# A change to a kernel

A Trainium2 kernel in raw Bass. Each change is traced through the code before it is run; then its result is given, and at the end why.

## The inputs

From the reference program:

~~~python
kernel_name = 'mk_xattn_ffn_d1_seqx_r8_11b690'
~~~

The reference program's inputs, by name, type and shape:

~~~text
x: float32 [64, 128, 128]
ctx_1024: float32 [64, 77, 128]
L0_xattn_Wk: float32 [128, 128]
L0_xattn_Wv: float32 [128, 128]
L0_xattn_bv: float32 [128]
L0_xattn_Wq: float32 [128, 128]
L0_xattn_bq: float32 [128]
L0_xattn_Wo: float32 [128, 128]
L0_xattn_bo: float32 [128]
L0_ffn_w1s: float32 [128, 512]
L0_ffn_w2s: float32 [128, 512]
L0_ffn_w3s: float32 [512, 128]
L0_ffn_W1: float32 [8, 128, 512]
L0_ffn_W2: float32 [8, 128, 512]
L0_ffn_W3: float32 [8, 512, 128]
L0_ffn_Wg: float32 [128, 8]
~~~

## The kernel

This version passes the check below. Parts that the changes do not touch are left out, as marked.

~~~python
from collections import namedtuple
from contextlib import ExitStack
import numpy as np
import concourse.bass as bass
from concourse import mybir
F32 = mybir.dt.float32
F32R = mybir.dt.float32r
BF16 = mybir.dt.bfloat16
I32 = mybir.dt.int32
ALU = mybir.AluOpType
ACT = mybir.ActivationFunctionType
AX = mybir.AxisListType
P = 128
B, K, D = 64, 77, 128
G = 4
NG = B // G
E, F = 8, 512
NK = F // P
TOK = B * P
R = 2 * P
TILES = (TOK + E * (R - 1)) // R
ROW = 2 * D + 1
PAD_TILES = TOK // R + 1
LIST_TILES = E * PAD_TILES + 1
RING = 6
STAGES = 4
LATE = 4
EPS = 1e-5
SCALE = 1.0 / float(np.sqrt(np.float32(D)))
KC = K + E
VC = D + E
SC = K + 1
UP_BANKS = ((0, 4), (2, 3))
T_BANKS = (7, 1)
LAST_BANKS = (1, 5, 6, 7)
NOWHERE = 4 * TOK
QUOTA = (0,) * 2 + (4,) * 10 + (3,) * 4
HALVES = (2,) * 4 + (1,) * 8 + (0,) * 4
Step = namedtuple("Step", "n lap slot")
def step(h, off, ring):
    lap, slot = divmod(off, ring)
    return Step(h * ring + off, h + lap, slot)
def later_than(s, k):
    return not isinstance(s.n, int) or s.n >= k
def chunks(i):
    first = sum(QUOTA[:i])
    return range(first, first + QUOTA[i])
def halves(i):
    first = sum(HALVES[:i])
    return range(first, first + HALVES[i])
def is_late(g):
    return g >= NG - LATE
def xattn_moe(nc, x, ctx_t, keys_in, values_in, w1s, w2s, w3s, W1, W2, W3, out):
    x_v = x.rearrange("b p d -> p b d")
    out_v = out.rearrange("b p d -> p b d")
    out_rows = out.rearrange("b p d -> (b p) d")
    rows = nc.dram_tensor("token_rows", (LIST_TILES * R, ROW), F32).ap()
    with ExitStack() as stack:
        def sb(name, shape, dt=F32):
            return stack.enter_context(nc.sbuf_tensor(name, shape, dt))
        def sem(name):
            return stack.enter_context(nc.semaphore(name))
        bank = [stack.enter_context(nc.psum_tensor(f"bank{i}", [P, 512], F32)) for i in range(6)]
        xy = stack.enter_context(nc.psum_tensor("xy", [P, 1024], F32))
        bank += [xy[:, 0:512], xy[:, 512:1024]]
        w12 = sb("w12", [P, (E + 1) * 4 * F], F32R)
        w3 = sb("w3", [P, (E + 1) * NK * D])
        res = sb("res", [P, B, D])
        parts_s = sb("parts_s", [P, 4 * G * P], F32R)
        shi = [parts_s[:, i * G * P:(i + 1) * G * P] for i in (0, 1)]
# ... lines 71 to 94 left out
        spare = sb("spare", [1, E])
        iota_t = sb("iota_t", [1, TILES])
        te_f = sb("te_f", [1, TILES])
        to_f = sb("to_f", [1, TILES])
        te = sb("te", [1, TILES], I32)
        to = sb("to", [1, TILES], I32)
        with ExitStack() as early:
            def eb(name, shape, dt=F32):
                return early.enter_context(nc.sbuf_tensor(name, shape, dt))
            raw = [eb(f"raw{i}", [P, F]) for i in range(2)]
            cxT = [eb(f"cxT{i}", [P, G * K]) for i in range(2)]
            kT = eb("kT", [P, G * KC])
            pr = eb("pr", [P, G * SC])
            prT = eb("prT", [P, G * P])
            vb = eb("vb", [P, G * VC])
            fold_k = eb("fold_k", [P, P])
            fold_v = eb("fold_v", [P, VC])
            keys_s = eb("keys_s", [P, 2 * P + 2 + E])
            values_s = eb("values_s", [P, 2 * P + VC + 2 * SC])
            center = eb("center", [P, P])
            qsum = eb("qsum", [P, 1])
            qcol = eb("qcol", [P, 1])
            neghalf = eb("neghalf", [P, G])
            weight = eb("weight", [P, E])
            st1 = [eb(f"st1_{i}", [P, G, 3]) for i in range(2)]
            ve1 = [eb(f"ve1_{i}", [P, G]) for i in range(2)]
            rs1 = [eb(f"rs1_{i}", [P, G]) for i in range(2)]
            nt1 = [eb(f"nt1_{i}", [P, G]) for i in range(2)]
            nb1 = [eb(f"nb1_{i}", [P, G]) for i in range(2)]
            std1 = [eb(f"std1_{i}", [P, G]) for i in range(4)]
            st2 = [eb(f"st2_{i}", [P, G, 3]) for i in range(2)]
            ve2 = [eb(f"ve2_{i}", [P, G]) for i in range(2)]
            rs2 = [eb(f"rs2_{i}", [P, G]) for i in range(2)]
            nmx = eb("nmx", [P, G])
            rsm = [eb(f"rsm{i}", [P, G]) for i in range(2)]
            lgx = [eb(f"lgx{i}", [P, G, E]) for i in range(2)]
            lgw = eb("lgw", [P, G, E])
            lg = eb("lg", [P, G, E])
            best = eb("best", [P, G])
            is_best = eb("is_best", [P, G, E])
            win = eb("win", [P, G])
            warm = eb("warm", [P, 1])
            at_row = eb("at_row", [P, G, E])
            pos_f = eb("pos_f", [P, G])
            pos = [eb(f"pos{i}", [P, G], I32) for i in range(4)]
            stage = [eb(f"stage{i}", [P, G * ROW]) for i in range(STAGES)]
        w12_t = [sb(f"w12_t{i}", [P, 4 * F], F32R) for i in range(2)]
        ws_raw = sg[1][:, 0:2 * F]
        tcmp = xn[0][0:1, 0:TILES * E].rearrange("p (c e) -> p c e", e=E)
        tskip = xn[1][0:1, 0:TILES * E].rearrange("p (c e) -> p c e", e=E)
        spent = res[:, :, :].rearrange("p b d -> p (b d)")
        w3_t = [spent[:, i * F:(i + 1) * F] for i in range(2)]
        row_in = [spent[:, 2 * F + i * 2 * ROW:2 * F + (i + 1) * 2 * ROW].rearrange("p (j c) -> p j c", j=2)
                  for i in range(RING)]
        y_part = spent[:, 0:LATE * G * D]
        row_out = [t[:, i * R:(i + 1) * R] for t in row_buf for i in range(RING // 3)]
        ge = sge
        gg = [sg[1][:, i * NK * R:(i + 1) * NK * R] for i in range(2)]
        wk_s, wq_s = keys_s[:, 0:P], keys_s[:, P:2 * P]
        bcol, wg = keys_s[:, 2 * P:2 * P + 2], keys_s[:, 2 * P + 2:]
        wo_s, wv_s, woT = values_s[:, 0:P], values_s[:, P:2 * P], values_s[:, 2 * P:2 * P + VC]
        bv_pad, bo_pad = values_s[:, 2 * P + VC:2 * P + VC + SC], values_s[:, 2 * P + VC + SC:]
        names = """keys_loaded values_loaded wshared_loaded w3_loaded w3s_loaded
        pool_consts consts center_ready
        wgc_ps wgc_sb fold_k_ps qsum_ready qcol_ready fold_k_sb wog_ps wog_sb fold_v_ps fold_v_sb kconst_ready vconst_ready
        wsplit_hi wsplit_lo half_split half_hi
        stats1 ve1_ready rs1_ready nt1_ready nb1_ready std1_ready xn_ready xnT_ps xnT_sb kT_ps kT_sb v_ps v_sb
        scores_ps nmax_ready lgx_ready exp_done rsum_ready prT_ps prT_sb att_ps res_ready stats2 ve2_ready rstd2
        lg_step xy_read choice onehot ranks_ps ranks_read pos_summed pos_ready counted
        n2_ready n2T_ps hi_ready lo_ready gate_ps up_ps gelu_done inner_ready down_ps acc_ready
        id_staged zero_acc lists_full pads_ready tiles_ready padded
        xT_ps x_hi x_ready w12_copied w3_copied r_up_ps r_gelu r_inner r_down_ps r_out
        y_read_last y_read_first last_based first_based last_down last_out y_stored
        act_passed dve_passed pool_passed""".split()
        S = {n: sem(n) for n in names}
        T = namedtuple("Sems", names)(**S)
        x_loaded = [sem(f"x_loaded{i}") for i in range(2)]
        cx_loaded = [sem(f"cx_loaded{i}") for i in range(2)]
        raw_loaded = [sem(f"raw_loaded{i}") for i in range(2)]
        listed = [sem(f"listed{i}") for i in range(STAGES)]
        tile_loaded = [sem(f"tile_loaded{i}") for i in range(RING)]
        scattered = [sem(f"scattered{i}") for i in range(RING)]
        def b4(ap, w=D):
            return ap.rearrange("p (g d) -> p g d", g=G)
        def group(g):
            return slice(g * G, (g + 1) * G)
        def pair(g, q):
            return res[:, g * G + 2 * q:g * G + 2 * q + 2, :].rearrange("p b d -> p d b")
        def staged(g):
            return stage[g % STAGES][:, :].rearrange("p (g c) -> p g c", g=G)
        def laps(g, ring):
            return g // ring + 1
        def tile(h, off):
            return step(h, off, RING)
        def t_ahead(t, k):
            lap, slot = divmod(t.slot + k, RING)
            return Step(t.n + k, t.lap + lap, slot)
        def t_has(s, k):
            return s is None or 0 <= s + k < TILES
        first = RING + 2
        loops = (TILES - 2 - first) // RING
        def run_routed(eng, slot):
            for s in range(-1, first):
                slot(step(0, s, RING), s)
            with eng.Fori(0, loops) as h:
                for u in range(RING):
                    slot(tile(h, first + u), None)
            for s in range(first + loops * RING, TILES):
                slot(tile(0, s), s)
        def carry(eng, passed):
            eng.sem_inc(passed, 1)
        block = stack.enter_context(nc.Block())
        @block.sync
        def _(sp):
            def load_x(g):
                if g >= 2:
                    sp.wait_ge(T.stats1, g - 1)
                sp.dma_start(res[:, group(g), :], x_v[:, group(g), :]).then_inc(x_loaded[g % 2], 16)
            def load_ctx(g):
                if g >= 2:
                    sp.wait_ge(T.v_ps, g - 1)
                sp.dma_start(cxT[g % 2][:, :], ctx_t[:, g * G * K:(g + 1) * G * K]).then_inc(cx_loaded[g % 2], 16)
            def load_half(n):
                if n >= 2:
                    sp.wait_ge(T.half_split, n - 1)
                src = (W1, W2)[n % 2]
                sp.dma_start(raw[n % 2][:, :], src[n // 2, :, :]).then_inc(raw_loaded[n % 2], 16)
            load_x(0)
            load_ctx(0)
            load_x(1)
            load_ctx(1)
            for dst, src in ((0, w1s), (1, w2s)):
                sp.dma_start(ws_raw[:, dst * F:(dst + 1) * F], src).then_inc(T.wshared_loaded, 16)
            sp.dma_start(w3[:, E * NK * D:].rearrange("p (s d) -> p s d", d=D),
                         w3s.rearrange("(k p) d -> p k d", p=P)).then_inc(T.w3s_loaded, 16)
            for i in range(NG):
                if i + 2 < NG:
                    load_x(i + 2)
                    load_ctx(i + 2)
                for n in halves(i):
                    load_half(n)
            sp.dma_start(w3[:, 0:E * NK * D].rearrange("p (s d) -> p s d", d=D),
                         W3.rearrange("e (k p) d -> p (e k) d", p=P)).then_inc(T.w3_loaded, 16)
            def pad(row):
                sp.dma_start(rows[bass.ds(row, R), :].rearrange("(j p) c -> p j c", j=2),
                             padding[:, :].unsqueeze(1).to_broadcast([P, 2, ROW])).then_inc(T.padded, 16)
            pad(E * PAD_TILES * R)
            sp.wait_ge(T.pads_ready, 1)
            for e in range(E):
                pad(sp.value_load(pad_i[0:1, e:e + 1], min_val=0, max_val=(LIST_TILES - 1) * R))
            def load_tile(t, first=False):
                row = sp.value_load(to[0:1, bass.ds(t.n, 1)], min_val=0, max_val=(LIST_TILES - 1) * R)
                if first:
                    sp.wait_ge(T.padded, (E + 1) * 16)
                    for r in range(STAGES):
                        sp.wait_ge(listed[r], G * 16 * (NG // STAGES))
                if later_than(t, RING):
                    sp.wait_ge(scattered[t.slot], 32 * t.lap)
                sp.dma_start(row_in[t.slot], rows[bass.ds(row, R), :].rearrange("(j p) c -> p j c", j=2)
                             ).then_inc(tile_loaded[t.slot], 16)
            sp.wait_ge(T.tiles_ready, 1)
            for k in range(RING):
                load_tile(tile(0, k), first=k == 0)
            with sp.Fori(1, TILES // RING) as h:
                for u in range(RING):
                    load_tile(tile(h, u))
            for k in range(TILES // RING * RING, TILES):
                load_tile(tile(0, k))
            for r in range(RING):
                sp.wait_ge(scattered[r], 32 * ((TILES - r + RING - 1) // RING))
            cut = (LATE - 1) * G * D
            first, last = slice((NG - LATE) * G, (NG - 1) * G), slice((NG - 1) * G, NG * G)
            sp.dma_start(y_part[:, cut:].rearrange("p (b d) -> p b d", d=D), out_v[:, last, :]).then_inc(T.y_read_last, 16)
            sp.dma_start(y_part[:, 0:cut].rearrange("p (b d) -> p b d", d=D), out_v[:, first, :]).then_inc(T.y_read_first, 16)
            sp.wait_ge(T.first_based, 1)
            sp.dma_start(out_v[:, first, :], y_part[:, 0:cut].rearrange("p (b d) -> p b d", d=D)
                         ).then_inc(T.y_stored, 16)
            def store(j, n):
                at = cut + j * D
                sp.wait_ge(T.last_out, j + n)
                sp.dma_start(out_v[:, (NG - 1) * G + j:(NG - 1) * G + j + n, :],
                             y_part[:, at:at + n * D].rearrange("p (b d) -> p b d", d=D)).then_inc(T.y_stored, 16)
            store(0, 2)
            store(3, 1)
            sp.wait_ge(T.y_stored, 4 * 16)
        @block.gpsimd
        def _(pool):
            def const(ins):
                ins.then_inc(T.pool_consts, 1)
            const(nc.gpsimd.memset(ident, 0.0))
            const(nc.gpsimd.memset(center[:, :], -1.0 / P))
            const(nc.gpsimd.memset(ones_b[:, :], 1.0))
            const(nc.gpsimd.memset(neghalf[:, :], -0.5))
            const(nc.gpsimd.memset(ones_f[:, :], 1.0))
            for g in range(G):
                const(nc.gpsimd.iota(start_b[:, g, :], [[PAD_TILES * R // P, E]], base=0, channel_multiplier=0,
                                     allow_small_or_imprecise_dtypes=True))
            pool.wait_ge(T.pool_consts, 9)
            nc.gpsimd.affine_select(out=center[:, :], in_=center[:, :], compare_op=ALU.not_equal, fill=1.0 - 1.0 / P,
                                    base=0, pattern=[[-1, P]], channel_multiplier=1).then_inc(T.center_ready, 1)
            nc.gpsimd.affine_select(out=ident, in_=ident, compare_op=ALU.not_equal, fill=1.0, base=0,
                                    pattern=[[-1, P]], channel_multiplier=1).then_inc(T.consts, 1)
            def rstd1(g):
                pool.wait_ge(T.stats1, g + 1)
                nc.gpsimd.tensor_scalar(ve1[g % 2][:, :], st1[g % 2][:, :, 2], 1.0 / D, EPS, ALU.mult, ALU.add
                                        ).then_inc(T.ve1_ready, 1)
                pool.wait_ge(T.ve1_ready, g + 1)
                nc.gpsimd.tensor_tensor(rs1[g % 2][:, :], ve1[g % 2][:, :], neghalf[:, :], ALU.pow
                                        ).then_inc(T.rs1_ready, 1)
                pool.wait_ge(T.rs1_ready, g + 1)
                nc.gpsimd.tensor_tensor(nt1[g % 2][:, :], st1[g % 2][:, :, 1], rs1[g % 2][:, :], ALU.mult
                                        ).then_inc(T.nt1_ready, 1)
                nc.gpsimd.tensor_tensor(std1[g % 4][:, :], ve1[g % 2][:, :], rs1[g % 2][:, :], ALU.mult
                                        ).then_inc(T.std1_ready, 1)
                pool.wait_ge(T.nt1_ready, g + 1)
                nc.gpsimd.tensor_scalar(nb1[g % 2][:, :], nt1[g % 2][:, :], -1.0, 1.0, ALU.mult, ALU.add
                                        ).then_inc(T.nb1_ready, 1)
            def norm1(g):
                pool.wait_ge(T.nb1_ready, g + 1)
                if g >= 2:
                    pool.wait_ge(T.xnT_ps, g - 1)
                for j in range(G):
                    last = nc.gpsimd.tensor_scalar(b4(xn[g % 2][:, :])[:, j, :], res[:, g * G + j, :],
                                                   rs1[g % 2][:, j:j + 1], nb1[g % 2][:, j:j + 1], ALU.mult, ALU.add)
                last.then_inc(T.xn_ready, 1)
            rstd1(0)
            norm1(0)
            nc.gpsimd.affine_select(out=tri[:, :], in_=ones_b[:, :], compare_op=ALU.is_gt, fill=0.0, base=0,
                                    pattern=[[1, P]], channel_multiplier=-1).then_inc(T.consts, 1)
            nc.gpsimd.affine_select(out=rest[:, :], in_=ones_b[:, :], compare_op=ALU.is_ge, fill=0.0, base=0,
                                    pattern=[[-1, P]], channel_multiplier=1).then_inc(T.consts, 1)
            const(nc.gpsimd.memset(padding[:, 0:2 * D], 0.0))
            const(nc.gpsimd.memset(padding[:, 2 * D:ROW].bitcast(I32), NOWHERE))
            const(nc.gpsimd.iota(weight[:, :], [[-1, E]], base=E, channel_multiplier=0,
                                 allow_small_or_imprecise_dtypes=True))
            const(nc.gpsimd.iota(start_e[:, :], [[PAD_TILES * R, E]], base=0, channel_multiplier=0,
                                 allow_small_or_imprecise_dtypes=True))
            const(nc.gpsimd.iota(iota_t[:, :], [[1, TILES]], base=0, channel_multiplier=0,
                                 allow_small_or_imprecise_dtypes=True))
            const(nc.gpsimd.iota(numbers[:, :], [[P, B]], base=0, channel_multiplier=1))
            rstd1(1)
            norm1(1)
            def split(n):
                base = n // 2 * 4 * F + n % 2 * 2 * F
                hi = w12[:, base:base + F]
                pool.wait_ge(raw_loaded[n % 2], 16 * laps(n, 2))
                nc.gpsimd.tensor_copy(hi, raw[n % 2][:, :]).then_inc(T.half_hi, 1)
                pool.wait_ge(T.half_hi, n + 1)
                nc.gpsimd.tensor_tensor(w12[:, base + F:base + 2 * F], raw[n % 2][:, :], hi.bitcast(F32), ALU.subtract
                                        ).then_inc(T.half_split, 1)
            def rstd2(g):
                pool.wait_ge(T.stats2, g + 1)
                nc.gpsimd.tensor_scalar(ve2[g % 2][:, :], st2[g % 2][:, :, 2], 1.0 / D, EPS, ALU.mult, ALU.add
                                        ).then_inc(T.ve2_ready, 1)
                pool.wait_ge(T.ve2_ready, g + 1)
                nc.gpsimd.tensor_tensor(rs2[g % 2][:, :], ve2[g % 2][:, :], neghalf[:, :], ALU.pow
                                        ).then_inc(T.rstd2, 1)
            def number_rows(g):
                if g >= STAGES:
                    pool.wait_ge(listed[g % STAGES], G * 16 * laps(g - STAGES, STAGES))
                nc.gpsimd.tensor_copy(staged(g).bitcast(I32)[:, :, 2 * D], numbers[:, group(g)]
                                      ).then_inc(T.id_staged, 1)
                if is_late(g):
                    nc.gpsimd.memset(staged(g)[:, :, 0:D], 0.0).then_inc(T.zero_acc, 1)
            def to_lists(g):
                pool.wait_ge(T.id_staged, g + 1)
                if is_late(g):
                    pool.wait_ge(T.zero_acc, g - (NG - LATE) + 1)
                else:
                    pool.wait_ge(T.acc_ready, g + 1)
                pool.wait_ge(T.pos_ready, g + 1)
                pool.wait_ge(T.n2_ready, g + 1)
                for j in range(G):
                    nc.gpsimd.indirect_dma_start(
                        rows, bass.IndirectOffsetOnAxis(ap=pos[g % 4][:, j:j + 1], axis=0),
                        stage[g % STAGES][:, j * ROW:(j + 1) * ROW], None, bounds_check=E * PAD_TILES * R - 1,
                        oob_is_err=False).then_inc(listed[g % STAGES], 16)
            for i in range(NG):
                if i >= 4:
                    to_lists(i - 4)
                if i >= 1:
                    rstd2(i - 1)
                if i >= 2 and is_late(i - 2):
                    to_lists(i - 2)
                for n in halves(i)[0:1]:
                    split(n)
                if i + 2 < NG:
                    rstd1(i + 2)
                    norm1(i + 2)
                if i >= 1:
                    number_rows(i - 1)
                for n in halves(i)[1:]:
                    split(n)
            to_lists(NG - 2)
            rstd2(NG - 1)
            number_rows(NG - 1)
            to_lists(NG - 1)
            def slot(t, s):
                if t_has(s, 0):
                    for j in range(2):
                        pool.wait_ge(T.r_out, 2 * t.n + j + 1)
                        carry(pool, T.pool_passed)
                        nc.gpsimd.indirect_dma_start(
                            out_rows, bass.IndirectOffsetOnAxis(ap=row_in[t.slot][:, j, 2 * D:ROW].bitcast(I32), axis=0),
                            row_out[t.slot][:, j * D:(j + 1) * D], None, bounds_check=TOK - 1, oob_is_err=False
                        ).then_inc(scattered[t.slot], 16)
            run_routed(pool, slot)
        @block.scalar
        def _(act):
            act.dma_start(keys_s[:, :], keys_in).then_inc(T.keys_loaded, 16)
            act.dma_start(values_s[:, :], values_in).then_inc(T.values_loaded, 16)
            act.wait_ge(T.wgc_sb, 1)
            nc.scalar.copy(kT[:, :].rearrange("p (g c) -> p g c", g=G)[:, :, K:KC],
                           wgc.unsqueeze(1).to_broadcast([P, G, E])).then_inc(T.kconst_ready, 1)
            act.wait_ge(T.wog_ps, 1)
            nc.scalar.copy(woT[:, P:VC], bank[3][:, 256:256 + E]).then_inc(T.wog_sb, 1)
            act.wait_ge(T.fold_v_ps, 1)
            nc.scalar.copy(fold_v[:, :], bank[4][:, 0:VC]).then_inc(T.fold_v_sb, 1)
            def evac_keys(g):
                act.wait_ge(T.kT_ps, g + 1)
                if g >= 1:
                    act.wait_ge(T.scores_ps, g)
                nc.scalar.copy(kT[:, :].rearrange("p (g c) -> p g c", g=G)[:, :, 0:K],
                               xy[:, 0:G * K].rearrange("p (g c) -> p g c", g=G)).then_inc(T.kT_sb, 1)
            def evac_x(g):
                act.wait_ge(T.xnT_ps, g + 1)
                if g >= 1:
                    act.wait_ge(T.scores_ps, g)
                nc.scalar.copy(xnT[:, :], bank[0][:, :]).then_inc(T.xnT_sb, 1)
            def evac_values(g):
                act.wait_ge(T.v_ps, g + 1)
                if g >= 1:
                    act.wait_ge(T.att_ps, g)
                nc.scalar.copy(vb[0:K, :].rearrange("p (h c) -> p h c", h=2),
                               xy[0:K, :].rearrange("p (h c) -> p h c", h=2)[:, :, 0:2 * VC]).then_inc(T.v_sb, 1)
            def gelu(n):
                act.wait_ge(T.gate_ps, n + 1)
                if n >= 2:
                    act.wait_ge(T.inner_ready, n - 1)
                nc.scalar.activation(sge[n % 2][:, :], bank[2][:, :], ACT.Gelu).then_inc(T.gelu_done, 1)
            def exponentials(g):
                act.wait_ge(T.nmax_ready, g + 1)
                act.wait_ge(T.lgx_ready, g + 1)
                if g >= 1:
                    act.wait_ge(T.prT_ps, g)
                    act.wait_ge(T.xy_read, g)
                for j in range(G):
                    last = nc.scalar.activation(pr[:, j * SC:j * SC + K], bank[4][:, j * KC:j * KC + K],
                                                ACT.Exp, bias=nmx[:, j:j + 1], scale=1.0,
                                                accum_out=pr[:, j * SC + K:j * SC + SC])
                last.then_inc(T.exp_done, 1)
            def evac_hi(g):
                act.wait_ge(T.n2T_ps, g + 1)
                if g >= 2:
                    act.wait_ge(T.up_ps, NK * (g - 1))
                nc.scalar.copy(shi[g % 2], bank[7]).then_inc(T.hi_ready, 1)
            def evac_probs(g):
                act.wait_ge(T.prT_ps, g + 1)
                if g >= 1:
                    act.wait_ge(T.att_ps, g)
                nc.scalar.copy(prT[0:SC, :], bank[4][0:SC, :]).then_inc(T.prT_sb, 1)
            for i in range(NG):
                a = i - 1
                evac_keys(i)
                evac_x(i)
                for n in chunks(i)[0:2]:
                    gelu(n)
                evac_values(i)
                for n in chunks(i)[2:3]:
                    gelu(n)
                nc.scalar.activation(warm[:, :], ones_f[:, :], ACT.Exp)
                exponentials(i)
                if a >= 0:
                    evac_hi(a)
                evac_probs(i)
                for n in chunks(i)[3:]:
                    gelu(n)
# ... lines 472 to 476 left out
            def copy_w12(t, w, e):
                if w == 0 and later_than(t, 2):
                    act.wait_ge(T.r_up_ps, 2 * (t.n - 1))
                    carry(act, T.act_passed)
                nc.scalar.copy(w12_t[t.slot % 2][:, w * 2 * F:(w + 1) * 2 * F],
                               w12[:, bass.ds(e * (4 * F) + w * 2 * F, 2 * F)].bitcast(F32)
                               ).then_inc(T.w12_copied, 1)
            def r_gelu(t, half):
                act.wait_ge(T.r_up_ps, 2 * t.n + half + 1)
                if later_than(t, 1):
                    act.wait_ge(T.r_inner, 2 * t.n - 1 + half)
                nc.scalar.activation(ge[half][:, :], bank[UP_BANKS[half][0]][:, :], ACT.Gelu).then_inc(T.r_gelu, 1)
            def load_expert(t):
                return act.value_load(te[0:1, bass.ds(t.n, 1)], min_val=0, max_val=E - 1)
            def slot(t, s):
                if t_has(s, 2):
                    f = t_ahead(t, 2)
                    e = load_expert(f)
                for half in range(2):
                    if t_has(s, 2):
                        copy_w12(f, half, e)
                    if t_has(s, 1):
                        r_gelu(t_ahead(t, 1), half)
# ... lines 500 to 511 left out
            run_routed(act, slot)
            act.wait_ge(T.r_inner, 2 * TILES)
            for k in range(NK):
                gelu(NK * (NG - 1) + k)
            act.wait_ge(T.last_out, 3)
            at = ((LATE - 1) * G + 2) * D
            act.dma_start(out_v[:, (NG - 1) * G + 2, :], y_part[:, at:at + D]).then_inc(T.y_stored, 16)
        @block.vector
        def _(dve):
            def stats1(g):
                dve.wait_ge(x_loaded[g % 2], 16 * laps(g, 2))
                if g >= 2:
                    dve.wait_ge(T.nt1_ready, g - 1)
                for q in range(2):
                    last = nc.vector.bn_stats(st1[g % 2][:, 2 * q:2 * q + 2, :].rearrange("p b c -> p (b c)"), pair(g, q))
                last.then_inc(T.stats1, 1)
            def residual(g):
                dve.wait_ge(T.att_ps, g + 1)
                dve.wait_ge(T.rsum_ready, g + 1)
                for j in range(G):
                    at = j // 2 * 512 + j % 2 * VC
                    last = nc.vector.scalar_tensor_tensor(res[:, g * G + j, :], xy[:, at:at + D], rsm[g % 2][:, j:j + 1],
                                                          res[:, g * G + j, :], ALU.mult, ALU.add)
                last.then_inc(T.res_ready, 1)
            def att_logits(g):
# ... lines 537 to 543 left out
                nc.vector.tensor_tensor(lg[:, :, :].rearrange("p (h j) e -> p h j e", h=2),
                                        lgw[:, :, :].rearrange("p (h j) e -> p h j e", h=2), at_x, ALU.add
                                        ).then_inc(T.lg_step, 1)
                dve.wait_ge(T.lg_step, 2 * g + 2)
                dve.sem_inc(T.xy_read, 1)
            def stats2(g):
                dve.wait_ge(T.res_ready, g + 1)
                if g >= 2:
                    dve.wait_ge(T.rstd2, g - 1)
                for q in range(2):
                    last = nc.vector.bn_stats(st2[g % 2][:, 2 * q:2 * q + 2, :].rearrange("p b c -> p (b c)"), pair(g, q))
                last.then_inc(T.stats2, 1)
            def choose_best(g):
                nc.vector.reduce_max(best[:, :], lg[:, :, :], AX.X).then_inc(T.choice, 1)
# ... lines 558 to 573 left out
            def norm2(g):
                dve.wait_ge(T.rstd2, g + 1)
                if g >= STAGES:
                    dve.wait_ge(listed[g % STAGES], G * 16 * laps(g - STAGES, STAGES))
                for j in range(G):
                    last = nc.vector.tensor_scalar(staged(g)[:, j, D:2 * D], res[:, g * G + j, :], st2[g % 2][:, j, 1:2],
                                                   rs2[g % 2][:, j:j + 1], ALU.subtract, ALU.mult)
                last.then_inc(T.n2_ready, 1)
            def maxima(g):
                dve.wait_ge(T.scores_ps, g + 1)
                sc = bank[4][:, 0:G * KC].rearrange("p (g c) -> p g c", g=G)
                nc.vector.tensor_reduce(nmx[:, :], sc[:, :, 0:K], AX.X, ALU.max, negate=True).then_inc(T.nmax_ready, 1)
                dve.wait_ge(T.std1_ready, g + 1)
                nc.vector.tensor_tensor(lgx[g % 2][:, :, :], sc[:, :, K:KC],
                                        std1[g % 4][:, :].unsqueeze(2).to_broadcast([P, G, E]), ALU.mult
                                        ).then_inc(T.lgx_ready, 1)
            def reciprocals(g):
                dve.wait_ge(T.exp_done, g + 1)
                nc.vector.reciprocal(rsm[g % 2][:, :], pr[:, :].rearrange("p (g c) -> p g c", g=G)[:, :, K]
                                     ).then_inc(T.rsum_ready, 1)
            def positions(g):
                dve.wait_ge(T.ranks_ps, g + 1)
                nc.vector.tensor_tensor(at_row[:, :, :], bank[5][:, 0:G * E].rearrange("p (g e) -> p g e", g=G),
                                        oh[g % 2][:, :, :], ALU.mult).then_inc(T.ranks_read, 1)
                dve.wait_ge(T.ranks_read, g + 1)
                nc.vector.tensor_reduce(pos_f[:, :], at_row[:, :, :], AX.X, ALU.add).then_inc(T.pos_summed, 1)
                dve.wait_ge(T.pos_summed, g + 1)
                nc.vector.tensor_copy(pos[g % 4][:, :], pos_f[:, :]).then_inc(T.pos_ready, 1)
            def low(g):
                dve.wait_ge(T.hi_ready, g + 1)
                nc.vector.tensor_tensor(slo[g % 2], bank[7], shi[g % 2].bitcast(F32), ALU.subtract
                                        ).then_inc(T.lo_ready, 1)
            def inner(n, slot=None):
                s, k = divmod(n, NK)
                dve.wait_ge(T.gelu_done, n + 1)
                dve.wait_ge(T.up_ps, n + 1)
                if k == 0 and 2 <= s < NG - 1:
                    dve.wait_ge(T.down_ps, s - 1)
                into = sg[s % 2 if slot is None else slot]
                nc.vector.tensor_tensor(into[:, k * 512:(k + 1) * 512], sge[n % 2][:, :], bank[3][:, :], ALU.mult
                                        ).then_inc(T.inner_ready, 1)
            def accumulate(g):
                dve.wait_ge(T.down_ps, g + 1)
                into = res[:, group(g), :] if is_late(g) else staged(g)[:, :, 0:D]
                nc.vector.tensor_tensor(into, res[:, group(g), :], b4(bank[1][:, :]), ALU.add).then_inc(T.acc_ready, 1)
            stats1(0)
            dve.wait_ge(T.fold_k_ps, 1)
            nc.vector.tensor_reduce(qsum[:, :], bank[2][:, 0:P], AX.X, ALU.add).then_inc(T.qsum_ready, 1)
            dve.wait_ge(T.qsum_ready, 1)
            nc.vector.tensor_scalar(qcol[:, :], qsum[:, :], bank[2][:, P:P + 1], -1.0 / D, ALU.subtract, ALU.mult
                                    ).then_inc(T.qcol_ready, 1)
            dve.wait_ge(T.qcol_ready, 1)
            nc.vector.tensor_scalar(fold_k[:, :], bank[2][:, 0:P], qcol[:, :], SCALE, ALU.add, ALU.mult
                                    ).then_inc(T.fold_k_sb, 1)
            dve.wait_ge(T.wgc_ps, 1)
# ... lines 629 to 643 left out
            for i in range(NG):
# ... lines 645 to 665 left out
                if a >= 0:
                    low(a)
                if 0 <= d < NG - LATE:
                    accumulate(d)
                for n in chunks(i)[3:]:
# ... lines 671 to 682 left out
            def link(ins):
                links[0] += 1
                ins.then_inc(T.choice, 1)
                dve.wait_ge(T.choice, links[0])
# ... lines 687 to 691 left out
            link(nc.vector.tensor_tensor(cnt[:, :], ranks, start_e[0:1, :], ALU.subtract))
            link(nc.vector.tensor_scalar(cnt_i[:, :], cnt[:, :], float(R - 1), None, ALU.add))
            link(nc.vector.tensor_single_scalar(cnt_i[:, :], cnt_i[:, :], int(np.log2(R)), ALU.arith_shift_right))
            link(nc.vector.tensor_copy(cnt[:, :], cnt_i[:, :]))
            accumulate(NG - 4)
            inner(NK * (NG - 3) + 3)
            low(end)
            link(nc.vector.tensor_tensor_scan(tend[:, :], ones_f[0:1, :].to_broadcast([1, E]), cnt[:, :], 0.0,
                                              ALU.mult, ALU.add))
            link(nc.vector.tensor_scalar(spare[:, :], cnt[:, :], -1.0, float(PAD_TILES), ALU.mult, ALU.add))
            link(nc.vector.tensor_tensor(tcmp, iota_t[:, :].unsqueeze(2).to_broadcast([1, TILES, E]),
                                         tend[:, :].unsqueeze(1).to_broadcast([1, TILES, E]), ALU.is_ge))
            inner(NK * (NG - 2))
            link(nc.vector.tensor_tensor(tskip, tcmp, spare[:, :].unsqueeze(1).to_broadcast([1, TILES, E]), ALU.mult))
            link(nc.vector.tensor_reduce(to_f[:, :], tskip, AX.X, ALU.add))
            link(nc.vector.tensor_tensor(to_f[:, :], to_f[:, :], iota_t[:, :], ALU.add))
            link(nc.vector.tensor_scalar(to[:, :], to_f[:, :], float(E * PAD_TILES), float(R), ALU.min, ALU.mult))
            link(nc.vector.tensor_reduce(te_f[:, :], tcmp, AX.X, ALU.add))
            link(nc.vector.tensor_scalar(te[:, :], te_f[:, :], float(E - 1), None, ALU.min))
            dve.sem_inc(T.tiles_ready, 1)
            inner(NK * (NG - 2) + 1)
            accumulate(NG - 3)
            inner(NK * (NG - 2) + 2)
            inner(NK * (NG - 2) + 3)
            def copy_w3(t):
                e = dve.value_load(te[0:1, bass.ds(t.n, 1)], min_val=0, max_val=E - 1)
                if later_than(t, 2):
                    dve.wait_ge(T.r_down_ps, 2 * (t.n - 1))
                    carry(dve, T.dve_passed)
                nc.vector.tensor_copy(w3_t[t.slot % 2], w3[:, bass.ds(e * F, F)]).then_inc(T.w3_copied, 1)
            def r_inner(t, half):
                dve.wait_ge(T.r_gelu, 2 * t.n + half + 1)
                if half == 0 and later_than(t, 2):
                    dve.wait_ge(T.r_down_ps, 2 * (t.n - 1))
                nc.vector.tensor_tensor(gg[t.slot % 2][:, half * F:(half + 1) * F], ge[half][:, :],
                                        bank[UP_BANKS[half][1]][:, :], ALU.mult).then_inc(T.r_inner, 1)
            def r_out(t, j):
                dve.wait_ge(T.r_down_ps, 2 * t.n + j + 1)
                if j == 0 and later_than(t, RING):
                    dve.wait_ge(scattered[t.slot], 32 * t.lap)
                nc.vector.tensor_tensor(row_out[t.slot][:, j * D:(j + 1) * D], row_in[t.slot][:, j, 0:D],
                                        bank[5 + j][:, 0:D], ALU.add).then_inc(T.r_out, 1)
            def parts(t):
                dve.wait_ge(T.xT_ps, t.n + 1)
                if later_than(t, 2):
                    dve.wait_ge(T.r_up_ps, 2 * (t.n - 1))
                src = bank[T_BANKS[t.slot % 2]][:, 0:R]
                nc.vector.tensor_copy(xh[t.slot % 2][:, :], src).then_inc(T.x_hi, 1)
                dve.wait_ge(T.x_hi, t.n + 1)
                nc.vector.tensor_tensor(xl[t.slot % 2][:, :], src, xh[t.slot % 2][:, :].bitcast(F32), ALU.subtract
                                        ).then_inc(T.x_ready, 1)
            def slot(t, s):
                if t_has(s, 2):
                    parts(t_ahead(t, 2))
                if t_has(s, 1):
                    copy_w3(t_ahead(t, 1))
                for half in range(2):
                    if t_has(s, 1):
                        r_inner(t_ahead(t, 1), half)
                    if t_has(s, 0):
                        r_out(t, half)
            dve.wait_ge(T.w3_loaded, 16)
            parts(tile(0, 0))
            accumulate(NG - 2)
            run_routed(dve, slot)
            for k in range(NK):
                inner(NK * end + k, slot=0)
            late = (NG - LATE) * G
            flat = res[:, late:NG * G, :].rearrange("p b d -> p (b d)")
            cut = (LATE - 1) * G * D
            dve.wait_ge(T.y_read_last, 16)
            nc.vector.tensor_tensor(y_part[:, cut:], y_part[:, cut:], flat[:, cut:], ALU.add).then_inc(T.last_based, 1)
            dve.wait_ge(T.y_read_first, 16)
            nc.vector.tensor_tensor(y_part[:, 0:cut], y_part[:, 0:cut], flat[:, 0:cut], ALU.add
                                    ).then_inc(T.first_based, 1)
            dve.wait_ge(T.last_based, 1)
            for j in range(G):
                dve.wait_ge(T.last_down, j + 1)
                at = cut + j * D
                nc.vector.tensor_tensor(y_part[:, at:at + D], y_part[:, at:at + D], bank[LAST_BANKS[j]][:, 0:D],
                                        ALU.add).then_inc(T.last_out, 1)
        @block.tensor
        def _(pe):
            mm, tr = nc.tensor.matmul, nc.tensor.transpose
            pe.wait_ge(T.keys_loaded, 16)
            mm(bank[2][:, 0:P], wk_s, wq_s, start=True, stop=True)
            mm(bank[2][:, P:P + 2], wk_s, bcol, start=True, stop=True).then_inc(T.fold_k_ps, 1)
            pe.wait_ge(T.center_ready, 1)
            mm(bank[3][:, 0:E], center[:, :], wg, start=True, stop=True).then_inc(T.wgc_ps, 1)
            pe.wait_ge(T.values_loaded, 16)
            pe.wait_ge(T.wgc_sb, 1)
            mm(bank[3][:, 256:256 + E], wo_s, wgc, start=True, stop=True).then_inc(T.wog_ps, 1)
            def transpose_in(g):
                pe.wait_ge(T.xn_ready, g + 1)
                if g >= 1:
                    pe.wait_ge(T.xnT_sb, g)
                for j in range(G):
                    last = tr(bank[0][:, j * P:(j + 1) * P], b4(xn[g % 2][:, :])[:, j, :], ident)
                last.then_inc(T.xnT_ps, 1)
            def keys(g):
                pe.wait_ge(cx_loaded[g % 2], 16 * laps(g, 2))
                if g >= 1:
                    pe.wait_ge(T.v_sb, g)
                mm(xy[:, 0:G * K], fold_k[:, :], cxT[g % 2][:, :], start=True, stop=True).then_inc(T.kT_ps, 1)
            def values(g):
                pe.wait_ge(T.kT_sb, g + 1)
                if g >= 1:
                    pe.wait_ge(T.xy_read, g)
                    pe.wait_ge(T.res_ready, g)
                if g >= 2:
                    pe.wait_ge(T.lo_ready, g - 1)
                for j in range(G):
                    at = j // 2 * 512 + j % 2 * VC
                    last = mm(xy[0:K, at:at + VC], cxT[g % 2][:, j * K:(j + 1) * K], fold_v[:, :], start=True, stop=True)
                last.then_inc(T.v_ps, 1)
            def scores(g):
                pe.wait_ge(T.xnT_sb, g + 1)
                pe.wait_ge(T.kT_sb, g + 1)
                if g >= 1:
                    pe.wait_ge(T.prT_sb, g)
                for j in range(G):
                    last = mm(bank[4][:, j * KC:(j + 1) * KC], xnT[:, j * P:(j + 1) * P],
                              kT[:, j * KC:(j + 1) * KC], start=True, stop=True)
                last.then_inc(T.scores_ps, 1)
            def transpose_probs(g):
                pe.wait_ge(T.exp_done, g + 1)
                pe.wait_ge(T.lgx_ready, g + 1)
                for j in range(G):
                    last = tr(bank[4][0:SC, j * P:(j + 1) * P], pr[:, j * SC:(j + 1) * SC], ident)
                last.then_inc(T.prT_ps, 1)
            def attend(g):
                pe.wait_ge(T.prT_sb, g + 1)
                pe.wait_ge(T.v_sb, g + 1)
                if g + 1 < NG:
                    pe.wait_ge(T.kT_sb, g + 2)
                if g >= 1:
                    pe.wait_ge(T.lo_ready, g)
                for j in range(G):
                    at = j // 2 * 512 + j % 2 * VC
                    last = mm(xy[:, at:at + VC], prT[0:SC, j * P:(j + 1) * P], vb[0:SC, j * VC:(j + 1) * VC],
                              start=True, stop=True)
                last.then_inc(T.att_ps, 1)
            def transpose_n2(g):
                pe.wait_ge(T.n2_ready, g + 1)
                if g + 1 < NG:
                    pe.wait_ge(T.v_sb, g + 2)
                for j in range(G):
                    last = tr(bank[7][:, j * P:(j + 1) * P], staged(g)[:, j, D:2 * D], ident)
                last.then_inc(T.n2T_ps, 1)
# ... lines 841 to 856 left out
            def down(g, half):
                if half == 0:
                    pe.wait_ge(T.inner_ready, NK * (g + 1))
                    if g >= 1:
                        pe.wait_ge(T.acc_ready, g)
                for j in range(2 * half, 2 * half + 2):
                    for k in range(NK):
                        last = mm(bank[1][:, j * D:(j + 1) * D], sg[g % 2][:, k * 512 + j * P:k * 512 + (j + 1) * P],
                                  w3[:, (E * NK + k) * D:(E * NK + k + 1) * D], start=k == 0, stop=k == NK - 1)
                if half:
                    last.then_inc(T.down_ps, 1)
            def count(first, batches, lhsT, rhs):
                return mm(bank[5][:, first * E:(first + batches) * E], lhsT, rhs,
                          start=False, stop=True, skip_group_check=True)
            def rank(g):
                pe.wait_ge(T.onehot, g + 1)
                all_oh = oh[g % 2][:, :, :].rearrange("p g e -> p (g e)")
                last = count(0, G, tri[:, :], all_oh)
                for j in range(G - 1):
                    last = count(j + 1, G - 1 - j, ones_b[:, :],
                                 oh[g % 2][:, j:j + 1, :].to_broadcast([P, G - 1 - j, E]))
                last.then_inc(T.ranks_ps, 1)
            def finish_count(g):
                pe.wait_ge(T.ranks_read, g + 1)
                all_oh = oh[g % 2][:, :, :].rearrange("p g e -> p (g e)")
                last = count(0, G, rest[:, :], all_oh)
                for j in range(1, G):
                    last = count(0, j, ones_b[:, :], oh[g % 2][:, j:j + 1, :].to_broadcast([P, j, E]))
                last.then_inc(T.counted, 1)
# ... lines 886 to 899 left out
            for i in range(NG):
                a, d = i - 1, i - 3
                down_now = 0 <= d < NG - LATE
                for n in chunks(i)[0:1]:
                    up(n)
# ... lines 905 to 945 left out
            def fetch_T(t):
                pe.wait_ge(tile_loaded[t.slot], 16 * (t.lap + 1))
                for j in range(2):
                    last = tr(bank[T_BANKS[t.slot % 2]][:, j * P:(j + 1) * P], row_in[t.slot][:, j, D:2 * D], ident)
                last.then_inc(T.xT_ps, 1)
# ... lines 951 to 965 left out
            def r_down(t, j):
                if j == 0:
                    pe.wait_ge(T.r_inner, 2 * (t.n + 1))
                    pe.wait_ge(T.w3_copied, t.n + 1)
                if later_than(t, 1):
                    pe.wait_ge(T.r_out, 2 * t.n - 1 + j)
                for k in range(NK):
                    last = mm(bank[5 + j][:, 0:D], gg[t.slot % 2][:, k * R + j * P:k * R + (j + 1) * P],
                              w3_t[t.slot % 2][:, k * D:(k + 1) * D], start=k == 0, stop=k == NK - 1)
                last.then_inc(T.r_down_ps, 1)
            def slot(t, s):
                if s == -1:
                    pe.wait_ge(T.x_ready, 1)
                    r_up(t_ahead(t, 1), 0)
                    pe.wait_ge(T.acc_ready, NG - 1)
                    fetch_T(t_ahead(t, 2))
                    r_up(t_ahead(t, 1), 1)
# ... lines 983 to 999 left out
            pe.wait_ge(T.inner_ready, NK * NG - 1)
            pe.wait_ge(T.r_out, 2 * TILES)
            for j in range(G):
                for k in range(NK - 1):
# ... lines 1004 to 1007 left out
            for j in range(G):
                mm(bank[LAST_BANKS[j]][:, 0:D], sg[0][:, k * 512 + j * P:k * 512 + (j + 1) * P],
                   w3[:, (E * NK + k) * D:(E * NK + k + 1) * D], start=False, stop=True).then_inc(T.last_down, 1)
_INS = ['x', 'ctx_t', 'keys_in', 'values_in', 'L0_ffn_w1s', 'L0_ffn_w2s', 'L0_ffn_w3s', 'L0_ffn_W1', 'L0_ffn_W2', 'L0_ffn_W3']
def kernel(**inputs):
# ... lines 1013 to 1025 left out
    for name in _INS:
        a = np.ascontiguousarray(laid[name])
        arrays[name] = a
        args.append(nc.dram_tensor(name, a.shape, mybir.dt.from_np(a.dtype), kind="ExternalInput").ap())
    args.append(nc.dram_tensor("y", (B, P, D), F32, kind="ExternalOutput").ap())
# ... lines 1031 to 1034 left out
~~~

## The check

Each version is built for the chip and then run in the instruction-level simulator with its race detector on. The run must end, and the outputs must be finite and agree with the reference within bounds. A version can fail by a data race, a semaphore race, a deadlock, NaN or inf, wrong values, a read of memory that it has not written, or a refusal by the build. The simulator fills memory that was never written with NaN and refuses most reads of bytes that still belong to an earlier tile. The race detector takes semaphore waits and drains, with what follows from them, as order. Queue order serves between TensorE's matmuls and transposes, except in the row-tile case below; on another engine it does not order a compute instruction's write after an earlier compute instruction's read, whatever the distance. It also counts as data races, when nothing orders them, two engines on one PSUM bank and 32-partition quadrant, reads included; two matmuls from different row tiles of one tiling mode into one bank and quadrant; and two Pool instructions in which different Q7 cores both read or both write the same 16 partitions, the cores being counted from each operand's start partition. A wait on an engine's compute instruction covers its earlier compute instructions. Most reads of SBUF or PSUM bytes last written under another tensor's name are refused, padding included.

## Change 1, to the kernel above

~~~diff
--- before.py
+++ after.py
@@ -164,7 +164,7 @@
         n2_ready n2T_ps hi_ready lo_ready gate_ps up_ps gelu_done inner_ready down_ps acc_ready
         id_staged zero_acc lists_full pads_ready tiles_ready padded
         xT_ps x_hi x_ready w12_copied w3_copied r_up_ps r_gelu r_inner r_down_ps r_out
-        y_read_last y_read_first last_based first_based last_down last_out y_stored
+        y_read_last last_based y_added last_down last_out y_stored
         act_passed dve_passed pool_passed""".split()
         S = {n: sem(n) for n in names}
         T = namedtuple("Sems", names)(**S)
@@ -263,12 +263,9 @@
             for r in range(RING):
                 sp.wait_ge(scattered[r], 32 * ((TILES - r + RING - 1) // RING))
             cut = (LATE - 1) * G * D
-            first, last = slice((NG - LATE) * G, (NG - 1) * G), slice((NG - 1) * G, NG * G)
-            sp.dma_start(y_part[:, cut:].rearrange("p (b d) -> p b d", d=D), out_v[:, last, :]).then_inc(T.y_read_last, 16)
-            sp.dma_start(y_part[:, 0:cut].rearrange("p (b d) -> p b d", d=D), out_v[:, first, :]).then_inc(T.y_read_first, 16)
-            sp.wait_ge(T.first_based, 1)
-            sp.dma_start(out_v[:, first, :], y_part[:, 0:cut].rearrange("p (b d) -> p b d", d=D)
-                         ).then_inc(T.y_stored, 16)
+            last = slice((NG - 1) * G, NG * G)
+            sp.dma_start(y_part[:, cut:].rearrange("p (b d) -> p b d", d=D), out_v[:, last, :]
+                         ).then_inc(T.y_read_last, 16)
             def store(j, n):
                 at = cut + j * D
                 sp.wait_ge(T.last_out, j + n)
@@ -276,7 +273,8 @@
                              y_part[:, at:at + n * D].rearrange("p (b d) -> p b d", d=D)).then_inc(T.y_stored, 16)
             store(0, 2)
             store(3, 1)
-            sp.wait_ge(T.y_stored, 4 * 16)
+            sp.wait_ge(T.y_stored, 3 * 16)
+            sp.wait_ge(T.y_added, 16)
         @block.gpsimd
         def _(pool):
             def const(ins):
@@ -399,6 +397,11 @@
                             row_out[t.slot][:, j * D:(j + 1) * D], None, bounds_check=TOK - 1, oob_is_err=False
                         ).then_inc(scattered[t.slot], 16)
             run_routed(pool, slot)
+            for r in range(RING):
+                pool.wait_ge(scattered[r], 32 * ((TILES - r + RING - 1) // RING))
+            pool.wait_ge(T.acc_ready, NG - 1)
+            late = slice((NG - LATE) * G, (NG - 1) * G)
+            nc.gpsimd.dma_start(out_v[:, late, :], res[:, late, :], accum_op=ALU.add).then_inc(T.y_added, 16)
         @block.scalar
         def _(act):
             act.dma_start(keys_s[:, :], keys_in).then_inc(T.keys_loaded, 16)
@@ -761,9 +764,6 @@
             cut = (LATE - 1) * G * D
             dve.wait_ge(T.y_read_last, 16)
             nc.vector.tensor_tensor(y_part[:, cut:], y_part[:, cut:], flat[:, cut:], ALU.add).then_inc(T.last_based, 1)
-            dve.wait_ge(T.y_read_first, 16)
-            nc.vector.tensor_tensor(y_part[:, 0:cut], y_part[:, 0:cut], flat[:, 0:cut], ALU.add
-                                    ).then_inc(T.first_based, 1)
             dve.wait_ge(T.last_based, 1)
             for j in range(G):
                 dve.wait_ge(T.last_down, j + 1)
~~~

### Trace

1. Hunks in order.
   - Names: `y_read_first` and `first_based` go and `y_added` comes, a net change of minus one semaphore.
   - SP tail: the read of `out_v[:, first, :]` into `y_part[:, 0:cut]`, the wait on `first_based` and the store of that part go. The read of `last` stays.
   - SP end: `y_stored` is waited to 3*16 instead of 4*16, and a wait `y_added` >= 16 is added.
   - Pool tail, after `run_routed`: waits on the six `scattered[r]` and on `acc_ready` >= NG - 1, then a DMA `out_v[:, late, :]` from `res[:, late, :]` with `accum_op=ALU.add`, incrementing `y_added`.
   - Vector tail: the wait on `y_read_first` and the add over `y_part[:, 0:cut]` go.

2. Constants. B = 64, G = 4 and NG = 16. R = 256 and TILES = (8192 + 2040)//256 = 39. RING = 6 and ROW = 257. LATE = 4, so the pool's `late` is slice(48, 60) and SP's `last` is slice(60, 64). `cut` = 3*4*128 = 1536.

3. Names. Does a printed line still use a removed name? `y_read_first` was used by one SP DMA and one Vector wait, and `first_based` by one SP wait and one Vector increment. All four are gone. The SP local `first` also goes. `load_tile` has its own parameter `first`, and `slice(...)` for `last` no longer unpacks a pair. In the pool block `late` is a fresh local and `is_late` is a different name. Nothing printed dangles.

4. Is the source of the new DMA complete? `res[:, 48:60, :]` is elements 6144 to 7680 of each partition. Its last writers are `residual(g)` and `accumulate(g)` for g = 12, 13, 14, where `into = res[:, group(g), :] if is_late(g)`. The loop calls `accumulate(d)` for `0 <= d < NG - LATE`, which is 12 increments of `acc_ready`. Then come `accumulate(NG - 4)`, `accumulate(NG - 3)` and `accumulate(NG - 2)`, giving 15. The pool waits for NG - 1 = 15, so group 14's add is covered, and with it every earlier Vector write. Group 15 has no `accumulate`: its down product goes through `LAST_BANKS` and `last_out`, and the new slice stops at batch 60.

5. Can something overwrite those source bytes in the routed phase? `spent` aliases `res` from element 0. `w3_t` takes 0 to 1024. `row_in` takes 1024 to 1024 + 6*514 = 4108. `y_part` takes 0 to 2048. All end below 6144. The x loads for these groups precede `stats1`, hence also `acc_ready`. All the views are of the one tensor `res`, so no other tensor's name is involved. The source is stable.

6. Is the destination written and settled? Accumulation reads DRAM rows of `out`, whose first writers are the pool's indirect scatters. These are DMAs from the same queue, and queue order does not order their data. The Trainium skill's DMA page says that an accumulating DMA reads its destination and writes it later with nothing holding the bytes, and that the earlier DMA's semaphore must be awaited. The waits are `32 * ((TILES - r + RING - 1) // RING)`. For r = 0, (39 + 5)//6 = 7 gives 224. For r = 2, 42//6 = 7 gives 224. For r = 3, 41//6 = 6 gives 192. For r = 5, 39//6 = 6 gives 192. Tiles 0, 6, ..., 36 are seven on slot 0; tiles 2, ..., 38 are seven on slot 2; tiles 3, ..., 33 are six on slot 3. Each tile makes two scatters of 16. The values are exact totals, so no later increment can fill in for an unfinished scatter.

7. Do the issued scatters match these totals? `run_routed` runs s = -1 to 7, then loops = (39 - 2 - 8)//6 = 4, covering 8 to 31, then 32 to 38. `t_has(-1, 0)` is false, so 39 tiles issue. The sum is 3*7 + 3*6 = 39. The pool can reach these values without SP acting further: tile loads, `r_out` and scatters do not wait on anything in the new tail. No cycle arises there.

8. Does every late row hold data before the add? `to_lists` runs for all 16 groups, and late groups stage zeros in columns 0 to D with their token number. The scatter writes `row_in + bank[5 + j]`, which is the expert part alone. Adding `res`, which holds residual plus shared part, gives the old sum: formerly `y_part[:, 0:cut] + flat[:, 0:cut]`, now `out + res`. These are the same two fp32 operands for an add. Source and destination agree in shape, [128, 12, 128], with batch b at partition p on both sides.

9. Could the pool's DMA meet the SP or Activation transfers? The SP read and stores touch batches 60 to 63 of `out`, and Activation stores batch 62. The accumulate covers batches 48 to 59. In DRAM, batch is outermost, so these are separate contiguous regions. In SBUF, SP writes `y_part[:, 1536:2048]` and the Vector engine reads `flat[:, 1536:]`, which is `res` 7680 to 8192. The new DMA reads 6144 to 7680. There is no overlap, even as bounding ranges.

10. Removed waits. SP's `first_based` wait stood ahead of `store(0, 2)`. Does the store need it? `store(0, 2)` waits `last_out` >= 2, which follows `last_based` and each final add. The Vector wait on `y_read_first` guarded only bytes 0 to `cut`, which no printed line reads now. `y_read_last` >= 16 still precedes the add on the last part, and `last_based` >= 1 the column adds.

11. SP's read into `y_part[:, 1536:2048]` overwrites parts of `row_in[0]` and `row_in[1]`. Those are read by `fetch_T`, by `r_out` and by the scatter's offsets. The six `scattered` waits still stand directly before it in SP, unchanged, so that hazard is closed.

12. End counts. `y_stored` receives `store(0, 2)`, `store(3, 1)` and Activation's batch 62, three times 16 = 48. The wait is 3*16. `y_added` has one DMA of 16 and one wait of 16. Nothing clears either. Both waits are reachable, and the output is complete when SP ends.

13. Legality. The skill's DMA page places per-element accumulate on the GpSimd queue only, and this DMA is issued there. Both sides are fp32, so no cast. Each destination element is named once. Runs are 128 elements, below the 2048 element limit of the adding unit. There are 128*12 = 1536 runs a side, 96 per engine, with a contiguous last dimension. The skill does not give the builder's keyword spelling, and no printed line contradicts `accum_op`.

14. The omitted body near the last matmuls (lines 1004 to 1007) is untouched. It bears on `last_down`, whose printed use is unchanged.

15. Weighing. The riskiest new access is the read-modify-write of `out` batches 48 to 59 after unordered scatters. The pool's full-count `scattered` waits close it, and `acc_ready` >= 15 closes the source. No fault was found. The remaining doubt is the builder's and simulator's treatment of an accumulating DMA into DRAM. The forecast is a pass.

Verdict before the run: it passes the check (chance of passing: 87 in 100).

### Result

The version passed the check. It also gave the right result on a Trainium2 chip.

## Why change 1 passed

A near version failed with a semaphore race:

~~~text
SemaphoreRace: SP (I-538) increments semaphore 188:y_stored from 48 to 64 and is not ordered after Pool (I-7361)'s wait for it >= 48, which can be met by Pool (I-1496) (incremented it to 16), Pool (I-1497) (incremented it to 32), Pool (I-1498) (incremented it to 48) and also by Pool (I-1497) (incremented it to 32), Pool (I-1498) (incremented it to 48) and this update: on hardware the wait may pass after either.
~~~

From that version to this one:

~~~diff
--- before.py
+++ after.py
@@ -165,5 +165,5 @@
         id_staged zero_acc lists_full pads_ready tiles_ready padded
         xT_ps x_hi x_ready w12_copied w3_copied r_up_ps r_gelu r_inner r_down_ps r_out
-        y_read_last last_based last_down last_out y_stored
+        y_read_last last_based y_added last_down last_out y_stored
         act_passed dve_passed pool_passed""".split()
         S = {n: sem(n) for n in names}
@@ -274,5 +274,6 @@
             store(0, 2)
             store(3, 1)
-            sp.wait_ge(T.y_stored, (LATE + 2) * 16)
+            sp.wait_ge(T.y_stored, 3 * 16)
+            sp.wait_ge(T.y_added, 16)
         @block.gpsimd
         def _(pool):
@@ -400,7 +401,6 @@
                 pool.wait_ge(scattered[r], 32 * ((TILES - r + RING - 1) // RING))
             pool.wait_ge(T.acc_ready, NG - 1)
-            for g in range(NG - LATE, NG - 1):
-                nc.gpsimd.dma_start(out_v[:, group(g), :], res[:, group(g), :], accum_op=ALU.add
-                                    ).then_inc(T.y_stored, 16)
+            late = slice((NG - LATE) * G, (NG - 1) * G)
+            nc.gpsimd.dma_start(out_v[:, late, :], res[:, late, :], accum_op=ALU.add).then_inc(T.y_added, 16)
         @block.scalar
         def _(act):
~~~

The new access reads and rewrites `out` batches 48 to 59 after indirect scatters. The DMA page says an accumulate holds nothing between its read and its write, so the earlier DMAs' semaphores must be awaited. The added Pool waits `scattered[r]` do this at exact totals: 224 for slots 0 to 2 and 192 for slots 3 to 5. `acc_ready` at NG - 1 = 15 completes the `res` source.

Completion counting could break too. The near version ran three Pool DMAs on `y_stored`, which the SP and Activation stores also increment. SP's own wait, `(LATE + 2) * 16` = 96, was the full total. The message blames another: Pool I-7361's wait >= 48, met by I-1496, I-1497 and I-1498, or by two of those plus SP I-538. That Pool wait is in no printed line; it is likely an end-of-queue wait on Pool's own DMAs.

Here `.then_inc(T.y_added, 16)` gives the single Pool DMA its own semaphore. No SP or Activation increment can fill it, and `y_stored` counts three stores to 48. The deciding rule comes from the message: a wait below a semaphore's total must not be reachable by different sets of increments. SP's wait on `y_stored` for 3*16 is the full total, so it needs all three stores, although SP and Activation share that semaphore. The DMA page warns likewise about two DMAs in flight sharing a semaphore.

The trace in hindsight. The forecast was right. Steps 6 and 7 decided it: full scatter totals (224 or 192 per slot, 39 tiles) before the accumulate, with step 4 closing the source at 15 increments. Step 12 covers the near version's fault: `y_added` has one DMA, `y_stored` three stores. It does not ask what sharing one semaphore between queues would do, and the Pool wait in the message could not be read from printed lines. The result settles the doubt in steps 13 and 15 about the builder and simulator accepting `accum_op` into DRAM, and the chip run gave the right values. Step 14 leaves the omitted last matmuls alone; the change does not touch them.

To carry over. When a DMA is moved to another queue, check whether other queues' DMAs also increment its completion semaphore, and if so that each increment a wait on it does not count is ordered after that wait or after the increments the wait counts. When it accumulates into DRAM, check that every earlier write of those bytes is awaited at its full count.
